# Round-0 attention output moved to the gate and hidden PSUM banks, with the tensor and vector engine order rearranged around it

A Trainium2 kernel in raw Bass, reviewed for correctness before it was run.

## The reference

~~~python
import numpy as np
import jax
import jax.numpy as jnp
def _softmax(x, axis=-1):
    return jax.nn.softmax(x, axis=axis)
def _gelu(x):
    return jax.nn.gelu(x, approximate=True)
def _silu(x):
    return jax.nn.silu(x)
def _sigmoid(x):
    return jax.nn.sigmoid(x)
def _layernorm(x, axis=-1, eps=1e-05):
    m = jnp.mean(x, axis=axis, keepdims=True)
    v = jnp.var(x, axis=axis, keepdims=True)
    return (x - m) / jnp.sqrt(v + eps)
def _scatter_add(tgt, idx, src, axis=0):
    return tgt.at[idx].add(src)
def _segment_sum(src, seg, n):
    return jax.ops.segment_sum(src, seg, n)
kernel_name = 'mk_cond_resid_d1_seqx_r4_55f2ae'
def setup_inputs(seed: int=0):
    np.random.seed(seed)
    _w = jnp.asarray
    def _rec_inputs():
        import jax
        import jax.numpy as jnp
        _rk = jax.random.key(seed)
        x = 7.22e-05 + 1 * jax.random.normal(jax.random.fold_in(_rk, 1), (128, 64, 256), jnp.float32)
        _lenS = 64 - jax.random.randint(jax.random.fold_in(_rk, 7), (128,), 0, max(1, 64 // 4) + 1, jnp.int32)
        _lenS2 = 64 - jax.random.randint(jax.random.fold_in(_rk, 8), (128,), 0, max(1, 64 // 4) + 1, jnp.int32)
        cond_256 = 0.000887014 + 1.03683 * jax.random.normal(jax.random.fold_in(_rk, 11), (128, 64), jnp.float32)
        return (x, cond_256)
    x, cond_256 = _rec_inputs()
    def _L0_cond_setup():
        import jax, jax.numpy as jnp
        import numpy as np
        D_MODEL = 256
        D_T = 64
        N_HEADS = 16
        HIDDEN = 4 * D_MODEL
        EPS = 1e-06
        def _tc_rmsnorm(x, t, gw, gb, bw, bb):
            g = (t @ gw.T + gb)[:, None, :]
            b = (t @ bw.T + bb)[:, None, :]
            inv_rms = jax.lax.rsqrt(jnp.mean(x * x, axis=-1, keepdims=True) + EPS)
            return g * x * inv_rms + b
        def _attention(x, Wq, Wk, Wv, Wo):
            B, L, D = x.shape
            H = N_HEADS
            dh = D // H
            scale = np.sqrt(dh).astype(np.float32)
            q = (x @ Wq.T).reshape(B, L, H, dh)
            k = (x @ Wk.T).reshape(B, L, H, dh)
            v = (x @ Wv.T).reshape(B, L, H, dh)
            attn = jnp.einsum('blhd,bmhd->bhlm', q, k) / scale
            p = jax.nn.softmax(attn, axis=-1)
            o = jnp.einsum('bhlm,bmhd->blhd', p, v).reshape(B, L, D)
            return o @ Wo.T
        def _swiglu(x, gate_w, hid_w, out_w):
            return jax.nn.silu(x @ gate_w.T) * (x @ hid_w.T) @ out_w.T
        key = jax.random.key(seed)
        ks = jax.random.split(key, 20)
        B, L = (8, 256)
        s_d = 1.0 / np.sqrt(D_MODEL)
        s_t = 1.0 / np.sqrt(D_T)
        s_h = 1.0 / np.sqrt(HIDDEN)
        return {'x': jax.random.normal(ks[0], (B, L, D_MODEL), jnp.float32), 't': jax.random.normal(ks[1], (B, D_T), jnp.float32), 'Wq': jax.random.normal(ks[2], (D_MODEL, D_MODEL), jnp.float32) * s_d, 'Wk': jax.random.normal(ks[3], (D_MODEL, D_MODEL), jnp.float32) * s_d, 'Wv': jax.random.normal(ks[4], (D_MODEL, D_MODEL), jnp.float32) * s_d, 'Wo': jax.random.normal(ks[5], (D_MODEL, D_MODEL), jnp.float32) * s_d, 'g1w': jax.random.normal(ks[6], (D_MODEL, D_T), jnp.float32) * s_t, 'g1b': jnp.ones((D_MODEL,), jnp.float32), 'b1w': jax.random.normal(ks[7], (D_MODEL, D_T), jnp.float32) * s_t, 'b1b': jnp.zeros((D_MODEL,), jnp.float32), 'g2w': jax.random.normal(ks[8], (D_MODEL, D_T), jnp.float32) * s_t, 'g2b': jnp.ones((D_MODEL,), jnp.float32), 'b2w': jax.random.normal(ks[9], (D_MODEL, D_T), jnp.float32) * s_t, 'b2b': jnp.zeros((D_MODEL,), jnp.float32), 'gate_w': jax.random.normal(ks[10], (HIDDEN, D_MODEL), jnp.float32) * s_d, 'hid_w': jax.random.normal(ks[11], (HIDDEN, D_MODEL), jnp.float32) * s_d, 'out_w': jax.random.normal(ks[12], (D_MODEL, HIDDEN), jnp.float32) * s_h}
    _L0_cond_all = _L0_cond_setup()
    _L0_cond_in = {k: v for k, v in _L0_cond_all.items() if k in ('Wq', 'Wk', 'Wv', 'Wo', 'g1w', 'g1b', 'b1w', 'b1b', 'g2w', 'g2b', 'b2w', 'b2b', 'gate_w', 'hid_w', 'out_w')}
    del _L0_cond_all
    return {'x': x, 'cond_256': cond_256, 'L0_cond_Wq': _L0_cond_in['Wq'], 'L0_cond_Wk': _L0_cond_in['Wk'], 'L0_cond_Wv': _L0_cond_in['Wv'], 'L0_cond_Wo': _L0_cond_in['Wo'], 'L0_cond_g1w': _L0_cond_in['g1w'], 'L0_cond_g1b': _L0_cond_in['g1b'], 'L0_cond_b1w': _L0_cond_in['b1w'], 'L0_cond_b1b': _L0_cond_in['b1b'], 'L0_cond_g2w': _L0_cond_in['g2w'], 'L0_cond_g2b': _L0_cond_in['g2b'], 'L0_cond_b2w': _L0_cond_in['b2w'], 'L0_cond_b2b': _L0_cond_in['b2b'], 'L0_cond_gate_w': _L0_cond_in['gate_w'], 'L0_cond_hid_w': _L0_cond_in['hid_w'], 'L0_cond_out_w': _L0_cond_in['out_w']}
def reference(x, cond_256, L0_cond_Wq, L0_cond_Wk, L0_cond_Wv, L0_cond_Wo, L0_cond_g1w, L0_cond_g1b, L0_cond_b1w, L0_cond_b1b, L0_cond_g2w, L0_cond_g2b, L0_cond_b2w, L0_cond_b2b, L0_cond_gate_w, L0_cond_hid_w, L0_cond_out_w):
    import jax
    import jax.numpy as jnp
    def _L0_cond_ref(x, t, Wq, Wk, Wv, Wo, g1w, g1b, b1w, b1b, g2w, g2b, b2w, b2b, gate_w, hid_w, out_w):
        import jax, jax.numpy as jnp
        import numpy as np
        D_MODEL = 256
        D_T = 64
        N_HEADS = 16
        HIDDEN = 4 * D_MODEL
        EPS = 1e-06
        def _tc_rmsnorm(x, t, gw, gb, bw, bb):
            g = (t @ gw.T + gb)[:, None, :]
            b = (t @ bw.T + bb)[:, None, :]
            inv_rms = jax.lax.rsqrt(jnp.mean(x * x, axis=-1, keepdims=True) + EPS)
            return g * x * inv_rms + b
        def _attention(x, Wq, Wk, Wv, Wo):
            B, L, D = x.shape
            H = N_HEADS
            dh = D // H
            scale = np.sqrt(dh).astype(np.float32)
            q = (x @ Wq.T).reshape(B, L, H, dh)
            k = (x @ Wk.T).reshape(B, L, H, dh)
            v = (x @ Wv.T).reshape(B, L, H, dh)
            attn = jnp.einsum('blhd,bmhd->bhlm', q, k) / scale
            p = jax.nn.softmax(attn, axis=-1)
            o = jnp.einsum('bhlm,bmhd->blhd', p, v).reshape(B, L, D)
            return o @ Wo.T
        def _swiglu(x, gate_w, hid_w, out_w):
            return jax.nn.silu(x @ gate_w.T) * (x @ hid_w.T) @ out_w.T
        x = x + _attention(_tc_rmsnorm(x, t, g1w, g1b, b1w, b1b), Wq, Wk, Wv, Wo)
        return x + _swiglu(_tc_rmsnorm(x, t, g2w, g2b, b2w, b2b), gate_w, hid_w, out_w)
    x = x + _L0_cond_ref(x, cond_256, L0_cond_Wq, L0_cond_Wk, L0_cond_Wv, L0_cond_Wo, L0_cond_g1w, L0_cond_g1b, L0_cond_b1w, L0_cond_b1b, L0_cond_g2w, L0_cond_g2b, L0_cond_b2w, L0_cond_b2b, L0_cond_gate_w, L0_cond_hid_w, L0_cond_out_w)
    return x
_drawn_inputs = setup_inputs
def setup_inputs(seed=0):
    import zlib
    import numpy as np
    out = dict(_drawn_inputs(seed))
    spreads = {'L0_cond_g1b': (1.0, 0.2),
     'L0_cond_b1b': (0.0, 0.1),
     'L0_cond_g2b': (1.0, 0.2),
     'L0_cond_b2b': (0.0, 0.1)}
    factors = {}
    for name, (base, spread) in spreads.items():
        noise = np.random.default_rng([zlib.crc32(name.encode()), seed]).standard_normal(out[name].shape)
        drawn = base * np.exp(spread * noise) if base else spread * noise
        out[name] = jnp.asarray(drawn.astype(out[name].dtype))
    for name, factor in factors.items():
        out[name] = (out[name] * factor).astype(out[name].dtype)
    return out
~~~

## The kernel before

This version passed the check below.

Parts that the change does not touch are left out, as marked.

~~~python
from contextlib import ExitStack
import concourse.bass as bass
from concourse import mybir
ALU = mybir.AluOpType
ACT = mybir.ActivationFunctionType
AX_X = mybir.AxisListType.X
F32 = mybir.dt.float32
F32R = mybir.dt.float32r
P = 128
B, L, D = 128, 64, 256
DT = 64
HEADS, DH = 16, 16
HID = 4 * D
EPS = 1e-6
SEQS = 8
TOK = SEQS * L
TILES = B // SEQS
BLK = TOK // P
CH = D // P
PAIRS = HEADS // 2
ROWS = 2 * DH
CHUNKS = HID // P
TOGETHER = P // ROWS
ROUNDS = PAIRS // TOGETHER
KEPT = 4
FILL_K, FILL_STEP = 8, 4
GATE, HIDDEN, Y, PAIR = 0, 1, 2, 4
def conditioned_block(nc, x, condT, modT, attW, gateT, hidT, outT, consts, out):
    x_t = x.rearrange("(t k s) l c -> t (s l) k c", k=BLK, s=P // L)
    out_t = out.rearrange("(t k s) l c -> t (s l) k c", k=BLK, s=P // L)
    with ExitStack() as ctx:
        def sb(name, shape, dt=F32):
            return ctx.enter_context(nc.sbuf_tensor(name, shape, dt))
        def sem(name):
            return ctx.enter_context(nc.semaphore(name))
        ps = ctx.enter_context(nc.psum_tensor("ps", [P, 8, 512], F32))
# ... lines 37 to 40 left out
        mod_bias = consts_sb[:, P + 4:]
        shared = sb("shared", [P, 4, BLK * D])
        raw = shared[:, :, :].rearrange("p (a b) n -> p a (b n)", a=2)
        att_w_hi = sb("att_w_hi", [P, 4, CH, D], F32R)
# ... lines 45 to 48 left out
        hid_w_lo = sb("hid_w_lo", [P, CH, HID], F32R)
        out_w_hi = sb("out_w_hi", [P, CHUNKS, D], F32R)
        out_w_lo = sb("out_w_lo", [P, CHUNKS, D], F32R)
        cond_sb = sb("cond_sb", [DT, B])
        result = sb("result", [P, BLK, D])
        mod_w = result[0:DT, :, :]
        mod = sb("mod", [P, 4, CH, B])
        eps = sb("eps", [P, BLK])
        minus_half = sb("minus_half", [P, BLK])
        x_in = sb("x_in", [P, BLK, D])
        ms1 = sb("ms1", [P, BLK])
        mse1 = sb("mse1", [P, BLK])
        inv1 = sb("inv1", [P, BLK])
        x_scaled1 = sb("x_scaled1", [P, BLK, D])
        xn1 = sb("xn1", [P, CH, TOK])
        xn1_hi = sb("xn1_hi", [P, CH, TOK], F32R)
        xn1_lo = sb("xn1_lo", [P, CH, TOK], F32R)
        queries = sb("queries", [P, CH, SEQS, 2, L])
        keys = sb("keys", [P, CH, TOK])
        values = sb("values", [P, BLK, D])
        row_max = sb("row_max", [P, TOGETHER, SEQS])
        probs = sb("probs", [P, TOGETHER, TOK])
# ... lines 71 to 75 left out
        attT_lo = sb("attT_lo", [P, 2, TOK], F32R)
        x_res = sb("x_res", [P, BLK, D])
        x_plus_x1 = sb("x_plus_x1", [P, BLK, D])
        x1 = shared[:, 2, :].rearrange("p (k n) -> p k n", k=BLK)
        ms2 = sb("ms2", [P, BLK])
        mse2 = sb("mse2", [P, BLK])
        inv2 = sb("inv2", [P, BLK])
        x_scaled2 = shared[:, 0, :].rearrange("p (k n) -> p k n", k=BLK)
        xn2 = shared[:, 1, :].rearrange("p (c n) -> p c n", c=CH)
        xn2_hi = sb("xn2_hi", [P, CH, TOK], F32R)
# ... lines 86 to 101 left out
        score_mm, max_done, shift_done, exp_done, summed, recip_done, divided, probsT_mm, probsT_done = map(
            sem, ["score_mm", "max_done", "shift_done", "exp_done", "summed", "recip_done", "divided", "probsT_mm",
                  "probsT_done"])
        pv_mm, attT_first, attT_done = map(sem, ["pv_mm", "attT_first", "attT_done"])
        attT_hi_done, attT_lo_done, proj_mm, x1_done, sum_done = map(
            sem, ["attT_hi_done", "attT_lo_done", "proj_mm", "x1_done", "sum_done"])
        ms2_done, mse2_done, inv2_done, scaled2, scaled2_rest = map(
            sem, ["ms2_done", "mse2_done", "inv2_done", "scaled2", "scaled2_rest"])
        xT2_done, gained2, xn2_first, xn2_second, xn2_hi_done, xn2_lo_first, xn2_lo_second = map(
            sem, ["xT2_done", "gained2", "xn2_first", "xn2_second", "xn2_hi_done", "xn2_lo_first", "xn2_lo_second"])
        gate_mm, hid_mm, tanh_done, silu_done, h_done, h_hi_done, h_lo_done, down_mm, result_done = map(
            sem, ["gate_mm", "hid_mm", "tanh_done", "silu_done", "h_done", "h_hi_done", "h_lo_done",
                  "down_mm", "result_done"])
        def wait(eng, semaphore, count):
            if not isinstance(count, int) or count > 0:
                eng.wait_ge(semaphore, count)
        def over_tiles(eng, iteration):
            iteration(0, attend=True, mlp=False, finish=False, ahead=True)
            iteration(1, attend=True, mlp=True, finish=False, ahead=True)
            with eng.Fori(2, TILES - 1) as t:
                iteration(t, attend=True, mlp=True, finish=True, ahead=True)
            iteration(TILES - 1, attend=True, mlp=True, finish=True, ahead=False)
            iteration(TILES, attend=False, mlp=True, finish=True, ahead=False)
            iteration(TILES + 1, attend=False, mlp=False, finish=True, ahead=False)
        def alone(t):
            return isinstance(t, int) and t == 0
        def bank_of(p):
            return PAIR + p % TOGETHER
        def heads_of(r, head):
            return ps[:, PAIR + 2 * r:PAIR + 2 * r + 2, :].rearrange(
                "p s (k h q) -> p (s k) h q", h=2, q=L)[:, :, head, :]
        block = ctx.enter_context(nc.Block())
        @block.sync
        def _(sp):
            sp.dma_start(x_in[:, :, :], x_t[0]).then_inc(x_loaded, 16)
            sp.dma_start(mod_w, modT).then_inc(mod_in, 16)
            sp.dma_start(raw[:, 0, :], attW).then_inc(att_w_in, 16)
            sp.dma_start(raw[:, 1, :].rearrange("p (c n) -> p c n", c=CH),
                         gateT.rearrange("(c p) n -> p c n", p=P)).then_inc(gate_w_in, 16)
            sp.wait_ge(w_split, 2)
            sp.dma_start(raw[:, 0, :].rearrange("p (c n) -> p c n", c=CH),
                         hidT.rearrange("(c p) n -> p c n", p=P)).then_inc(hid_w_in, 16)
            sp.wait_ge(w_split, 3)
            sp.dma_start(raw[:, 1, :].rearrange("p (j n) -> p j n", j=CHUNKS),
                         outT.rearrange("(j p) n -> p j n", p=P)).then_inc(out_w_in, 16)
            def iteration(t, attend, mlp, finish, ahead):
                if finish and (attend or mlp):
                    sp.wait_ge(result_done, 2 * (t - 1))
                    sp.dma_start(out_t[t - 2], result[:, :, :]).then_inc(stored, 16)
                if finish and not (attend or mlp):
                    for half in range(2):
                        blocks = slice(2 * half, 2 * half + 2)
                        sp.wait_ge(result_done, 2 * (t - 1) - 1 + half)
                        sp.dma_start(out_t[t - 2, :, blocks, :], result[:, blocks, :]).then_inc(stored, 16)
                if ahead:
                    sp.wait_ge(x_res_done, t + 1)
                    sp.wait_ge(scaled1, t + 1)
# ... lines 159 to 162 left out
        def _(pool):
# ... lines 164 to 177 left out
            def low_norm2(u):
                pool.wait_ge(xn2_hi_done, CH * u + 1)
                wait(pool, hid_mm, CHUNKS * u)
                nc.gpsimd.tensor_tensor(xn2_lo[:, 0, :], xn2[:, 0, :], xn2_hi[:, 0, :].bitcast(F32),
                                        ALU.subtract).then_inc(xn2_lo_first, 1)
            def low_hidden(u, j):
                pool.wait_ge(h_hi_done, CHUNKS * u + j + 1)
                wait(pool, down_mm, CHUNKS * u + j - KEPT + 1)
                nc.gpsimd.tensor_tensor(h_lo[:, j % KEPT, :], h[:, j % 2, :], h_hi[:, j % KEPT, :].bitcast(F32),
                                        ALU.subtract).then_inc(h_lo_done, 1)
# ... lines 188 to 256 left out
        def _(act):
# ... lines 258 to 265 left out
            def mean_squares(u, src, ready, counts, squares, transposed, ms, ms_done):
                wait(act, transposed, CH * u)
                for k in range(BLK):
                    if k % 2 == 0:
                        act.wait_ge(ready, counts[k // 2])
# ... lines 271 to 290 left out
            def high_norm2(u, c):
                act.wait_ge((xn2_first, xn2_second)[c], u + 1)
                wait(act, hid_mm, CHUNKS * u)
                nc.scalar.copy(xn2_hi[:, c, :], xn2[:, c, :]).then_inc(xn2_hi_done, 1)
            def first_keys(u):
                act.wait_ge(k_mm, CH * u + 1)
                nc.scalar.copy(keys[:, 0, :], ps[:, PAIR, :]).then_inc(k_act_done, 1)
            def first_queries(u):
                act.wait_ge(q_mm, CH * u + 1)
# ... lines 300 to 304 left out
            def first_values(u):
                act.wait_ge(v_mm, 2 * u + 1)
                wait(act, pv_mm, ROUNDS * u)
                nc.scalar.copy(values[:, 0:2, :], ps[:, PAIR, :].rearrange("p (k n) -> p k n", k=2)
                               ).then_inc(v_act_done, 1)
            def tanh(u, j):
                act.wait_ge(gate_mm, CHUNKS * u + j + 1)
                wait(act, h_done, CHUNKS * u + j)
                nc.scalar.activation(act_g[:, :], ps[:, GATE, :], ACT.Tanh, scale=0.5).then_inc(tanh_done, 1)
            def high_hidden(u, j):
                act.wait_ge(h_done, CHUNKS * u + j + 1)
                wait(act, down_mm, CHUNKS * u + j - KEPT + 1)
                nc.scalar.copy(h_hi[:, j % KEPT, :], h[:, j % 2, :]).then_inc(h_hi_done, 1)
            def exp(t, p):
# ... lines 319 to 321 left out
            def keep_transposed(t, p):
                act.wait_ge(probsT_mm, PAIRS * t + p + 1)
                wait(act, pv_mm, ROUNDS * t + p // TOGETHER)
                nc.scalar.copy(probsT[:, p % TOGETHER, :], ps[:, bank_of(p), :]).then_inc(probsT_done, 1)
            def first_heads(t, r):
                act.wait_ge(pv_mm, ROUNDS * t + r + 1)
                wait(act, attT_lo_done, ROUNDS * t + r)
                nc.scalar.activation(attT.rearrange("p (b q) -> p b q", q=L),
                                     heads_of(r, 0), ACT.Copy, scale=own_head[:, 0:1]).then_inc(attT_first, 1)
            def high_attention(t, r):
                act.wait_ge(attT_done, ROUNDS * t + r + 1)
                wait(act, proj_mm, 2 * t)
                nc.scalar.copy(attT_hi[:, r, :].rearrange("p (k s q) -> p s k q", s=2, q=L),
# ... lines 335 to 451 left out
        def _(dve):
# ... lines 453 to 481 left out
            def low_norm2(u):
                dve.wait_ge(xn2_hi_done, CH * u + 2)
                wait(dve, hid_mm, CHUNKS * u)
                nc.vector.tensor_tensor(xn2_lo[:, 1, :], xn2[:, 1, :], xn2_hi[:, 1, :].bitcast(F32),
                                        ALU.subtract).then_inc(xn2_lo_second, 1)
            def second_keys(u):
                dve.wait_ge(k_mm, CH * u + 2)
                nc.vector.tensor_copy(keys[:, 1, :], ps[:, PAIR + 1, :]).then_inc(k_dve_done, 1)
            def second_queries(u):
                dve.wait_ge(q_mm, CH * u + 2)
                for head in range(2):
                    last = nc.vector.tensor_scalar(
                        queries[:, 1, :, head, :], ps[:, GATE + 1, :].rearrange("p (b q) -> p b q", q=L),
                        head_mask[:, head:head + 1], None, ALU.mult)
                last.then_inc(q_dve_done, 1)
            def second_values(u):
                dve.wait_ge(v_mm, 2 * u + 2)
                wait(dve, pv_mm, ROUNDS * u)
                nc.vector.tensor_copy(values[:, 2:4, :], ps[:, PAIR + 1, :].rearrange("p (k n) -> p k n", k=2)
                                      ).then_inc(v_dve_done, 1)
            def row_maxima(t, p):
                dve.wait_ge(score_mm, ROUNDS * t + p // TOGETHER + 1)
                nc.vector.tensor_reduce(row_max[:, p % TOGETHER, :],
                                        ps[:, bank_of(p), :].rearrange("p (b k) -> p b k", k=L),
# ... lines 506 to 513 left out
            def reciprocals(t, p):
# ... lines 515 to 520 left out
                nc.vector.reciprocal(recip[:, p % TOGETHER, :], sums[:, p % TOGETHER, :]).then_inc(recip_done, 1)
            def second_heads(t, r):
                dve.wait_ge(attT_first, ROUNDS * t + r + 1)
                dst = attT.rearrange("p (b q) -> p b q", q=L)
                nc.vector.scalar_tensor_tensor(dst, heads_of(r, 1), own_head[:, 1:2], dst,
                                               ALU.mult, ALU.add).then_inc(attT_done, 1)
            def low_attention(t, r):
                dve.wait_ge(attT_hi_done, ROUNDS * t + r + 1)
                wait(dve, proj_mm, 2 * t)
                by_seq = "p (k s q) -> p s k q"
                for seq in range(2):
                    last = nc.vector.tensor_tensor(
                        attT_lo[:, r, :].rearrange(by_seq, s=2, q=L)[:, seq, :, :],
                        attT.rearrange("p (s k q) -> p s k q", s=2, q=L)[:, seq, :, :],
                        attT_hi[:, r, :].rearrange(by_seq, s=2, q=L)[:, seq, :, :].bitcast(F32), ALU.subtract)
                last.then_inc(attT_lo_done, 1)
            def silu(u, j):
                dve.wait_ge(tanh_done, CHUNKS * u + j + 1)
                nc.vector.scalar_tensor_tensor(act_g[:, :], act_g[:, :], 1.0, ps[:, GATE, :],
                                               ALU.add, ALU.mult).then_inc(silu_done, 1)
            def hidden(u, j):
                dve.wait_ge(silu_done, CHUNKS * u + j + 1)
                dve.wait_ge(hid_mm, CHUNKS * u + j + 1)
                wait(dve, h_lo_done, CHUNKS * u + j - 1)
                nc.vector.scalar_tensor_tensor(h[:, j % 2, :], act_g[:, :], 0.5, ps[:, HIDDEN, :],
                                               ALU.mult, ALU.mult).then_inc(h_done, 1)
            def results(u):
                dve.wait_ge(down_mm, CHUNKS * (u + 1))
                dve.wait_ge(sum_done, u + 1)
                wait(dve, stored, 16 * u)
# ... lines 551 to 554 left out
            def add_biases(norm):
                dve.wait_ge(consts_in, 16)
                dve.wait_ge(mod_mm, 2 * CH * (norm + 1))
                for m in (2 * norm, 2 * norm + 1):
                    for c in range(CH):
                        at = ((m % 2) * CH + c) * B
                        nc.vector.tensor_scalar(mod[:, m, c, :], ps[:, Y + norm, at:at + B],
                                                mod_bias[:, m * CH + c:m * CH + c + 1], None,
                                                ALU.add).then_inc(mod_done, 1)
                dve.wait_ge(mod_done, 2 * CH * (norm + 1))
            add_biases(0)
            scale_rows(0, x_in, inv1, inv1_done, x_scaled1, xT1_done, scaled1)
            first_norm1(0, PAIR)
            for c in range(CH):
                dve.wait_ge(xn1_hi_done, c + 1)
# ... lines 570 to 581 left out
            def first_residual(t):
                wait(dve, sum_done, t)
                wait(dve, ms2_done, t)
                if isinstance(t, int) and t == 0:
                    dve.wait_ge(w_split, 5)
                dve.wait_ge(x_res_done, t + 1)
                for half in range(2):
                    dve.wait_ge(proj_mm, 2 * t + half + 1)
                    nc.vector.tensor_tensor(x1[:, 2 * half:2 * half + 2, :],
                                            ps[:, PAIR + 2 + half, :].rearrange("p (k n) -> p k n", k=2),
                                            x_res[:, 2 * half:2 * half + 2, :], ALU.add).then_inc(x1_done, 1)
            def iteration(t, attend, mlp, finish, ahead):
# ... lines 594 to 607 left out
                    reciprocals(t, 0)
                if mlp:
                    silu(t - 1, 1)
                if attend:
                    row_maxima(t, 3)
                if mlp:
                    hidden(t - 1, 1)
                if attend:
                    shift(t, 2)
                    shift(t, 3)
                if mlp:
                    silu(t - 1, 2)
                if attend:
                    reciprocals(t, 1)
                if mlp:
                    hidden(t - 1, 2)
                if attend:
                    reciprocals(t, 2)
                if mlp:
                    silu(t - 1, 3)
                    hidden(t - 1, 3)
                if attend:
                    reciprocals(t, 3)
                if mlp:
                    silu(t - 1, 4)
                    hidden(t - 1, 4)
                    silu(t - 1, 5)
                if attend:
                    second_heads(t, 0)
                if ahead:
                    scale_rows(t + 1, x_in, inv1, inv1_done, x_scaled1, xT1_done, scaled1)
                if mlp:
                    hidden(t - 1, 5)
                if attend:
                    row_maxima(t, 4)
                    shift(t, 4)
                if ahead:
                    first_norm1(t + 1, GATE)
                if attend:
                    row_maxima(t, 5)
                    reciprocals(t, 4)
                    shift(t, 5)
                    row_maxima(t, 6)
                    shift(t, 6)
                    row_maxima(t, 7)
                    reciprocals(t, 5)
                    reciprocals(t, 6)
                    shift(t, 7)
                if mlp:
                    silu(t - 1, 6)
                if attend:
                    reciprocals(t, 7)
                    low_attention(t, 0)
                if mlp:
                    hidden(t - 1, 6)
                if ahead:
                    second_queries(t + 1)
                if attend:
                    second_heads(t, 1)
                    low_attention(t, 1)
                if ahead:
                    second_keys(t + 1)
# ... lines 670 to 681 left out
            over_tiles(dve, iteration)
        @block.tensor
        def _(pe):
            def three_passes(dst, a_hi, a_lo, b_hi, b_lo, first, last, skip=False):
                nc.tensor.matmul(dst, a_hi, b_hi, start=first, stop=False, skip_group_check=skip)
                nc.tensor.matmul(dst, a_hi, b_lo, start=False, stop=False, skip_group_check=skip)
                return nc.tensor.matmul(dst, a_lo, b_hi, start=False, stop=last, skip_group_check=skip)
            def transpose_norm1(u, c, bank):
                pe.wait_ge(scaled1, u + 1)
                for k in range(BLK):
                    last = nc.tensor.transpose(ps[:, bank, k * P:(k + 1) * P],
                                               x_scaled1[:, k, c * P:(c + 1) * P], ident)
                last.then_inc(xT1_done, 1)
            def transpose_norm2(u, c):
                pe.wait_ge(scaled2, u + 1)
                pe.wait_ge(scaled2_rest, u + 1)
                pe.wait_ge(x1_done, 2 * u + 2)
                for k in range(BLK):
                    last = nc.tensor.transpose(ps[:, PAIR + 2 + c, k * P:(k + 1) * P],
                                               x_scaled2[:, k, c * P:(c + 1) * P], ident)
                last.then_inc(xT2_done, 1)
            def channel_major(m, c, dst):
                w = slice(c * P, (c + 1) * P)
                for i in range(CH):
                    nc.tensor.matmul(dst, att_w_hi[:, m, i, w], xn1_hi[:, i, :], start=i == 0, stop=False)
                    nc.tensor.matmul(dst, att_w_lo[:, m, i, w], xn1_hi[:, i, :], start=False, stop=False)
                for i in range(CH):
                    last = nc.tensor.matmul(dst, att_w_hi[:, m, i, w], xn1_lo[:, i, :], start=False, stop=i == CH - 1)
                return last
            def keep_clock_up(products, bank=Y + 1):
                for n in range(products):
                    nc.tensor.matmul(ps[:, bank, :], att_w_hi[:, 0, 0, 0:P],
                                     att_w_hi[:, 1, :, :].rearrange("p c n -> p (c n)"), start=True, stop=True)
            def project_k(u, c):
                pe.wait_ge(xn1_lo_done, CH * u + CH)
                wait(pe, probsT_done, PAIRS * (u - 1) + TOGETHER + c + 1)
                channel_major(1, c, ps[:, PAIR + c, :]).then_inc(k_mm, 1)
            def project_q(u, c):
                pe.wait_ge(xn1_lo_done, CH * u + CH)
                wait(pe, (silu_done, h_done)[c], CHUNKS * (u - 1) - 1)
                channel_major(0, c, ps[:, GATE + c, :]).then_inc(q_mm, 1)
            def project_v(u, half, probs_of=None):
                pe.wait_ge((k_act_done, k_dve_done)[half], u + 1)
                for k in (2 * half, 2 * half + 1):
                    tok = slice(k * P, (k + 1) * P)
                    for i in range(CH):
                        if probs_of is not None and k % 2 == 1 and i == CH - 1:
                            wait_for_probs(probs_of, 1)
                        last = three_passes(ps[:, PAIR + k // 2, (k % 2) * D:(k % 2) * D + D],
                                            xn1_hi[:, i, tok], xn1_lo[:, i, tok],
                                            att_w_hi[:, 2, i, :], att_w_lo[:, 2, i, :], i == 0, i == CH - 1)
                last.then_inc(v_mm, 1)
            def scores(t, r):
                if r == 0:
                    pe.wait_ge(k_act_done, t + 1)
                    pe.wait_ge(k_dve_done, t + 1)
                    pe.wait_ge(q_act_done, t + 1)
                    pe.wait_ge(q_dve_done, t + 1)
                    pe.wait_ge(v_act_done, t + 1)
                    pe.wait_ge(v_dve_done, t + 1)
                    wait(pe, gained2, t)
                    wait(pe, xn2_second, t)
                else:
                    pe.wait_ge(attT_done, ROUNDS * t + r)
                for b in range(SEQS):
                    tok = slice(b * L, (b + 1) * L)
                    for g in range(TOGETHER):
                        rows = slice(g * ROWS, g * ROWS + ROWS)
                        last = nc.tensor.matmul(ps[:, bank_of(g), tok],
                                                queries[rows, r, b, :, :].rearrange("p h q -> p (h q)"),
                                                keys[rows, r, tok], start=True, stop=True)
                last.then_inc(score_mm, 1)
            def transpose_probs(t, p):
                pe.wait_ge(divided, PAIRS * t + p + 1)
                for k in range(BLK):
                    last = nc.tensor.transpose(ps[:, bank_of(p), k * P:(k + 1) * P],
                                               probs[:, p % TOGETHER, k * P:(k + 1) * P], ident)
                last.then_inc(probsT_mm, 1)
            def wait_for_probs(t, r):
                pe.wait_ge(probsT_done, PAIRS * t + TOGETHER * (r + 1))
            def values_probs(t, r):
                for k in range(BLK):
                    tok = slice(k * P, (k + 1) * P)
                    for seq in range(2):
                        rows = slice(seq * L, seq * L + L)
                        for g in range(TOGETHER):
                            chans = slice((TOGETHER * r + g) * ROWS, (TOGETHER * r + g + 1) * ROWS)
                            last = nc.tensor.matmul(ps[g * ROWS:(g + 1) * ROWS, PAIR + 2 * r + seq, tok],
                                                    values[rows, k, chans], probsT[rows, g, tok],
                                                    start=True, stop=True)
                last.then_inc(pv_mm, 1)
            def gate(u, j, probs_of=None):
                wait(pe, silu_done, CHUNKS * u + j)
                if j == 0:
                    pe.wait_ge(xn2_hi_done, CH * u + CH)
                w = slice(j * P, (j + 1) * P)
                for i in range(CH):
                    nc.tensor.matmul(ps[:, GATE, :], gate_w_hi[:, i, w], xn2_hi[:, i, :], start=i == 0, stop=False)
                    nc.tensor.matmul(ps[:, GATE, :], gate_w_lo[:, i, w], xn2_hi[:, i, :], start=False, stop=False)
                if j == 0:
                    pe.wait_ge(xn2_lo_first, u + 1)
                    pe.wait_ge(xn2_lo_second, u + 1)
                for i in range(CH):
                    if probs_of is not None and i == CH - 1:
                        wait_for_probs(probs_of, 0)
                    last = nc.tensor.matmul(ps[:, GATE, :], gate_w_hi[:, i, w], xn2_lo[:, i, :], start=False,
                                            stop=i == CH - 1)
                last.then_inc(gate_mm, 1)
            def hid(u, j):
                wait(pe, h_done, CHUNKS * u + j)
                w = slice(j * P, (j + 1) * P)
                for i in range(CH):
                    nc.tensor.matmul(ps[:, HIDDEN, :], hid_w_hi[:, i, w], xn2_hi[:, i, :], start=i == 0, stop=False)
                    nc.tensor.matmul(ps[:, HIDDEN, :], hid_w_lo[:, i, w], xn2_hi[:, i, :], start=False, stop=False)
                for i in range(CH):
                    last = nc.tensor.matmul(ps[:, HIDDEN, :], hid_w_hi[:, i, w], xn2_lo[:, i, :], start=False,
                                            stop=i == CH - 1)
                last.then_inc(hid_mm, 1)
            def gate_hidden(u, j):
                gate(u, j)
                hid(u, j)
            def down(u, j):
                pe.wait_ge(h_lo_done, CHUNKS * u + j + 1)
                if j == 0:
                    wait(pe, result_done, 2 * u)
                for k in range(BLK):
                    tok = slice(k * P, (k + 1) * P)
                    last = three_passes(ps[:, Y + k // 2, (k % 2) * D:(k % 2) * D + D],
                                        h_hi[:, j % KEPT, tok], h_lo[:, j % KEPT, tok],
                                        out_w_hi[:, j, :], out_w_lo[:, j, :],
                                        j == 0 and k % 2 == 0, j == CHUNKS - 1, skip=True)
                last.then_inc(down_mm, 1)
            def gains_and_shifts(norm):
                for m in (2 * norm, 2 * norm + 1):
                    for c in range(CH):
                        at = ((m % 2) * CH + c) * B
                        nc.tensor.matmul(ps[:, Y + norm, at:at + B], mod_w[:, m, c * P:(c + 1) * P], cond_sb[:, :],
                                         start=True, stop=True).then_inc(mod_mm, 1)
            pe.wait_ge(mod_in, 2 * 16)
            gains_and_shifts(0)
            pe.wait_ge(consts_in, 16)
            for c in range(CH):
                transpose_norm1(0, c, PAIR + c)
            gains_and_shifts(1)
            pe.wait_ge(w_hi_done, 1)
            keep_clock_up(FILL_K, HIDDEN)
            pe.wait_ge(w_split, 1)
            for c in range(CH):
                project_k(0, c)
            for c in range(CH):
                project_q(0, c)
            pe.wait_ge(w_split, 2)
            for half in range(2):
                project_v(0, half)
            def project_out(t):
                pe.wait_ge(attT_lo_done, ROUNDS * t + ROUNDS)
                for k in range(BLK):
                    tok = slice(k * P, (k + 1) * P)
                    for c in range(CH):
                        last = three_passes(ps[:, PAIR + 2 + k // 2, (k % 2) * D:(k % 2) * D + D],
                                            attT_hi[:, c, tok], attT_lo[:, c, tok],
                                            att_w_hi[:, 3, c, :], att_w_lo[:, 3, c, :], c == 0, c == CH - 1)
                    if k % 2:
                        last.then_inc(proj_mm, 1)
            def iteration(t, attend, mlp, finish, ahead):
                u = t - 1
                filled = isinstance(t, int) and t == 0
                if filled:
                    pe.wait_ge(mod_done, 4 * CH)
                if attend:
                    scores(t, 0)
                if mlp and isinstance(t, int) and t == 1:
                    pe.wait_ge(w_split, 5)
                if mlp:
                    gate(u, 0)
                    hid(u, 0)
                    gate(u, 1)
                    hid(u, 1)
                    down(u, 0)
                    gate(u, 2)
                if filled:
                    keep_clock_up(FILL_STEP)
                if attend:
                    transpose_probs(t, 0)
                if mlp:
                    hid(u, 2)
                    gate(u, 3)
                    hid(u, 3)
                if filled:
                    keep_clock_up(FILL_STEP)
                if attend:
                    transpose_probs(t, 1)
                if mlp:
                    gate(u, 4)
                if filled:
                    keep_clock_up(FILL_STEP)
                if attend:
                    transpose_probs(t, 2)
                if mlp:
                    hid(u, 4)
                if filled:
                    keep_clock_up(FILL_STEP)
                if attend:
                    transpose_probs(t, 3)
                if filled:
                    keep_clock_up(FILL_STEP)
                if mlp:
                    gate(u, 5, probs_of=t if attend else None)
                elif attend:
                    wait_for_probs(t, 0)
                if attend:
                    values_probs(t, 0)
                if mlp:
                    hid(u, 5)
                if filled:
                    keep_clock_up(FILL_STEP)
                if attend:
                    scores(t, 1)
                if ahead:
                    if mlp:
                        pe.wait_ge(h_done, CHUNKS * u + 6)
                    for c in range(CH):
                        transpose_norm1(t + 1, c, GATE + c)
                if mlp:
                    down(u, 1)
                    down(u, 2)
                    if ahead:
                        pe.wait_ge(gained1, t + 2)
                    gate(u, 6)
                    down(u, 3)
                if attend:
                    transpose_probs(t, 4)
                if mlp:
                    if ahead:
                        pe.wait_ge(xn1_second, t + 2)
                    hid(u, 6)
                    down(u, 4)
                if ahead:
                    project_k(t + 1, 0)
                    project_q(t + 1, 0)
                if attend:
                    transpose_probs(t, 5)
                    transpose_probs(t, 6)
                if ahead:
                    project_q(t + 1, 1)
                if attend:
                    transpose_probs(t, 7)
                if ahead:
                    project_v(t + 1, 0, probs_of=t)
                elif attend:
                    wait_for_probs(t, 1)
                if attend:
                    values_probs(t, 1)
                if mlp:
                    if ahead:
                        pe.wait_ge(q_act_done, t + 2)
                    gate(u, 7)
                if ahead:
                    project_k(t + 1, 1)
                if attend:
                    project_out(t)
                if mlp:
                    if ahead:
                        pe.wait_ge(q_dve_done, t + 2)
                    hid(u, 7)
                    down(u, 5)
                if ahead:
                    project_v(t + 1, 1)
# ... lines 950 to 952 left out
                if mlp:
                    down(u, 6)
                    down(u, 7)
            over_tiles(pe, iteration)
_NAMES = ["x", "condT", "modT", "attT", "gateT", "hidT", "outT", "consts"]
def kernel(**inputs):
# ... lines 959 to 975 left out
    for name in _NAMES:
        v = np.ascontiguousarray(laid[name])
        arrays[f"in_{name}"] = v
        args.append(nc.dram_tensor(f"in_{name}", v.shape, mybir.dt.from_np(v.dtype), kind="ExternalInput").ap())
    args.append(nc.dram_tensor("out_0", (B, L, D), F32, kind="ExternalOutput").ap())
    conditioned_block(nc, *args)
    r = run_bass_kernel_spmd(nc, [arrays], core_ids=[0])
    return r.results[0]["out_0"]
~~~

## The change

The change removes the tensor engine's stall between the first round's values product and the second round's scores. Round 0 of `values_probs` now writes banks 0 and 1 (`GATE`, `HIDDEN`) instead of 4 and 5, so `scores(t, 1)` can reuse banks 4 to 7 without waiting for the heads to be read. `hid(u, 5)`, `down(u, 1)` and `down(u, 2)` move ahead of the values product to cover the wait for the transposed probabilities. The `attT_done` wait moves to the next writers of banks 0 and 1, and the vector engine runs `second_heads(t, 0)` after `hidden(t - 1, 5)`.

~~~diff
--- before.py
+++ after.py
@@ -126,10 +126,13 @@
         def alone(t):
             return isinstance(t, int) and t == 0
         def bank_of(p):
             return PAIR + p % TOGETHER
+        def attention_bank(r):
+            return (GATE, PAIR + 2)[r]
         def heads_of(r, head):
-            return ps[:, PAIR + 2 * r:PAIR + 2 * r + 2, :].rearrange(
+            first = attention_bank(r)
+            return ps[:, first:first + 2, :].rearrange(
                 "p s (k h q) -> p (s k) h q", h=2, q=L)[:, :, head, :]
         block = ctx.enter_context(nc.Block())
         @block.sync
         def _(sp):
@@ -631,15 +634,14 @@
                 if mlp:
                     silu(t - 1, 4)
                     hidden(t - 1, 4)
                     silu(t - 1, 5)
+                if ahead:
+                    scale_rows(t + 1, x_in, inv1, inv1_done, x_scaled1, xT1_done, scaled1)
+                if mlp:
+                    hidden(t - 1, 5)
                 if attend:
                     second_heads(t, 0)
-                if ahead:
-                    scale_rows(t + 1, x_in, inv1, inv1_done, x_scaled1, xT1_done, scaled1)
-                if mlp:
-                    hidden(t - 1, 5)
-                if attend:
                     row_maxima(t, 4)
                     shift(t, 4)
                 if ahead:
                     first_norm1(t + 1, GATE)
@@ -740,10 +742,8 @@
                     pe.wait_ge(v_act_done, t + 1)
                     pe.wait_ge(v_dve_done, t + 1)
                     wait(pe, gained2, t)
                     wait(pe, xn2_second, t)
-                else:
-                    pe.wait_ge(attT_done, ROUNDS * t + r)
                 for b in range(SEQS):
                     tok = slice(b * L, (b + 1) * L)
                     for g in range(TOGETHER):
                         rows = slice(g * ROWS, g * ROWS + ROWS)
@@ -765,13 +765,13 @@
                     for seq in range(2):
                         rows = slice(seq * L, seq * L + L)
                         for g in range(TOGETHER):
                             chans = slice((TOGETHER * r + g) * ROWS, (TOGETHER * r + g + 1) * ROWS)
-                            last = nc.tensor.matmul(ps[g * ROWS:(g + 1) * ROWS, PAIR + 2 * r + seq, tok],
+                            last = nc.tensor.matmul(ps[g * ROWS:(g + 1) * ROWS, attention_bank(r) + seq, tok],
                                                     values[rows, k, chans], probsT[rows, g, tok],
                                                     start=True, stop=True)
                 last.then_inc(pv_mm, 1)
-            def gate(u, j, probs_of=None):
+            def gate(u, j):
                 wait(pe, silu_done, CHUNKS * u + j)
                 if j == 0:
                     pe.wait_ge(xn2_hi_done, CH * u + CH)
                 w = slice(j * P, (j + 1) * P)
@@ -781,10 +781,8 @@
                 if j == 0:
                     pe.wait_ge(xn2_lo_first, u + 1)
                     pe.wait_ge(xn2_lo_second, u + 1)
                 for i in range(CH):
-                    if probs_of is not None and i == CH - 1:
-                        wait_for_probs(probs_of, 0)
                     last = nc.tensor.matmul(ps[:, GATE, :], gate_w_hi[:, i, w], xn2_lo[:, i, :], start=False,
                                             stop=i == CH - 1)
                 last.then_inc(gate_mm, 1)
             def hid(u, j):
@@ -799,14 +797,17 @@
                 last.then_inc(hid_mm, 1)
             def gate_hidden(u, j):
                 gate(u, j)
                 hid(u, j)
-            def down(u, j):
+            def down(u, j, probs_of=None):
                 pe.wait_ge(h_lo_done, CHUNKS * u + j + 1)
                 if j == 0:
                     wait(pe, result_done, 2 * u)
                 for k in range(BLK):
                     tok = slice(k * P, (k + 1) * P)
+                    if probs_of is not None and k == BLK - 1:
+                        pe.wait_ge(h_done, CHUNKS * u + 6)
+                        wait_for_probs(probs_of, 0)
                     last = three_passes(ps[:, Y + k // 2, (k % 2) * D:(k % 2) * D + D],
                                         h_hi[:, j % KEPT, tok], h_lo[:, j % KEPT, tok],
                                         out_w_hi[:, j, :], out_w_lo[:, j, :],
                                         j == 0 and k % 2 == 0, j == CHUNKS - 1, skip=True)
@@ -885,31 +886,29 @@
                     transpose_probs(t, 3)
                 if filled:
                     keep_clock_up(FILL_STEP)
                 if mlp:
-                    gate(u, 5, probs_of=t if attend else None)
+                    gate(u, 5)
+                    hid(u, 5)
+                    down(u, 1)
+                    down(u, 2, probs_of=t if attend else None)
                 elif attend:
                     wait_for_probs(t, 0)
                 if attend:
                     values_probs(t, 0)
-                if mlp:
-                    hid(u, 5)
-                if filled:
-                    keep_clock_up(FILL_STEP)
-                if attend:
                     scores(t, 1)
-                if ahead:
-                    if mlp:
-                        pe.wait_ge(h_done, CHUNKS * u + 6)
+                if mlp:
+                    down(u, 3)
+                if ahead:
+                    pe.wait_ge(attT_done, ROUNDS * t + 1)
                     for c in range(CH):
                         transpose_norm1(t + 1, c, GATE + c)
                 if mlp:
-                    down(u, 1)
-                    down(u, 2)
                     if ahead:
                         pe.wait_ge(gained1, t + 2)
+                    elif attend:
+                        pe.wait_ge(attT_done, ROUNDS * t + 1)
                     gate(u, 6)
-                    down(u, 3)
                 if attend:
                     transpose_probs(t, 4)
                 if mlp:
                     if ahead:
~~~

## The check

The check is the build for the chip, then a run in the instruction-level simulator with its race detector on. The run must end, and the outputs must be finite and agree with the reference within bounds. The ways it can end:

A. it passes
B. a data race: two accesses to the same memory (SBUF, PSUM or DRAM) that nothing orders, a PSUM bank conflict among them
C. a semaphore race: a wait that different increments can meet, or an increment or clear that is not ordered with a wait and can change what the wait sees
D. deadlock or hang: instructions wait on each other for ever, whether the build finds the cycle, the simulator stops, or the run times out
E. NaN or inf turns up in an output or on the way
F. wrong values: finite, but they differ from the reference by more than the check allows
G. a read of memory that was never written or still holds another tile's data, or an access out of bounds
H. the build refuses the kernel: no space, an operand or instruction that the hardware rules do not allow, or a check of the builder such as low-precision accumulation
I. the chip stops the program with an error

## The review, before the run

**Banks 0 and 1 before `values_probs(t, 0)`.** With the MLP running, they hold `gate(u, 5)` and `hid(u, 5)`. Their readers are `tanh` and `silu` (bank 0) and `hidden` (bank 1). `down(u, 2, probs_of=t)` executes `pe.wait_ge(h_done, CHUNKS * u + 6)` at `k == BLK - 1`. The sixth `h_done` is `hidden(u, 5)`, which waits on `silu_done`, which waits on `tanh_done`, so all three readers are finished. At t = 0 the last contents are `project_q(0, c)`. `scores(0, 0)` already waits for `q_act_done` and `q_dve_done`. Safe.

**Banks 0 and 1 after it.** The readers are `first_heads` on the scalar engine and `second_heads` on the vector engine, chained by `attT_first`. `attT_done` rises once per round, so `ROUNDS * t + 1` means exactly round 0.
- With `ahead`, the next writer is `transpose_norm1`, behind the new wait.
- At t = TILES-1 it is `gate(u, 6)`, behind `elif attend`; `hid(u, 6)` comes later.
- At t = TILES nothing attends, and `probs_of` is None.

Only `scores(t, 1)` (banks 4-7) and `down(u, 3)` (banks 2-3) lie between. Safe.

**Banks 4 to 7.** `scores(t, 1)` overwrites transposed probabilities 0 to 3. `wait_for_probs(t, 0)` demands `probsT_done >= 8t + 4`, so the scalar engine's copies are done. It runs inside `down(u, 2)`, or in the `elif attend` arm at t = 0. The dropped `attT_done` wait protected banks 4 and 5 only from the old head reads, and those reads are now in 0 and 1. Round 1 stays in 6 and 7 behind `wait_for_probs(t, 1)`.

**Bank collisions in the array.** The two `seq` row tiles still write different banks, `attention_bank(r) + seq`. `scores(t, 1)` follows at once but writes other banks. The gate and hidden groups are closed before `start=True` reaches their banks.

**SBUF reuse.** `probsT` is protected by `pv_mm` in `keep_transposed`. `attT` is protected by `attT_lo_done` in `first_heads`. `queries` and `keys` are rewritten after `project_q` and `project_k`, which follow `scores(t, 1)` in tensor order. `h_hi`/`h_lo` slots keep their `down_mm` counts, and the downs only move earlier.

**Deadlock.** The new edge is that `pv_mm = 2t + 1` needs `hidden(u, 5)`.
- On the vector engine `hidden(t - 1, 5)` now precedes `second_heads(t, 0)`; the old order would have closed a cycle.
- `hidden(u, 5)` needs `h_lo_done >= 8u + 4`, hence chunk 3's high and low parts. Those slots need no down of this tile (3 - 4 + 1 = 0).
- `down(u, 1)` and `down(u, 2)` need `8u + 2` and `8u + 3`, which is weaker.
- `scale_rows(t + 1)` precedes `hidden(u, 5)`. It needs `inv1_done` and two earlier norm-1 transposes, which were issued in iteration t-1.

**Least trusted place.** The scalar engine's iteration order is not shown. It must issue `tanh(u, 5)`, `high_hidden(u, 3)` and the mean squares of tile t+1 before `first_heads(t, 0)`. The GpSimd work leading to `inv1` must not sit behind anything that follows it.

The old vector order makes this likely: `silu(t - 1, 5)`, `second_heads(t, 0)` and `scale_rows(t + 1)` stood side by side. An order with `tanh` 5 or the mean squares after `first_heads` would have stalled the vector engine in the previous version. `hidden(u, 3)` is also issued before `reciprocals(t, 3)`, well ahead of the round-0 product.

**Shapes and numerics.** `heads_of` slices `0:2` or `6:8`, the same shape and stride as before. Operands and arithmetic are unchanged. Dropping one `keep_clock_up` removes only discarded products.

Chances: A 0.80, B 0.05, C 0.01, D 0.10, E 0.01, F 0.01, G 0.01, H 0.01, I 0.00.

Forecast: A

## The result

The version passed the check.

## An earlier try

An earlier version of this change deadlocked:

~~~text
DeadlockException: Deadlock detected!
simulate(): machine quiescent with 6 timeline(s) still parked — deadlock:
  core 0 I-1554: parked on SemWait { wait: SyncWait { sync_type: semaphore, id: 144, ant_name: Some("attT_first"), wait_mode: sem_ge_imm, wait_value: Some(3), wait_reg: None }, receive_overhead_ns: 7 }
  core 0 I-1556: parked on DeviceAcquire { device: Engine { engine: DVE, component: WAIT_STAGE }, role: OTHER, parts: DeviceParts { mask: 65535, mode: 0 } }
  core 0 I-179: parked on SemWait { wait: SyncWait { sync_type: semaphore, id: 123, ant_name: Some("xn1_hi_done"), wait_mode: sem_ge_imm, wait_value: Some(5), wait_reg: None }, receive_overhead_ns: 8 }
  core 0 I-2735: parked on SemWait { wait: SyncWait { sync_type: semaphore, id: 167, ant_name: Some("h_done"), wait_mode: sem_ge_imm, wait_value: Some(6), wait_reg: None }, receive_overhead_ns: 12 }
  core 0 I-4313: parked on SemWait { wait: SyncWait { sync_type: semaphore, id: 171, ant_name: Some("result_done"), wait_mode: sem_ge_reg, wait_value: None, wait_reg: Some("SP_tmp_73") }, receive_overhead_ns: 0 }
[cut]
~~~

From that version to this one:

~~~diff
--- before.py
+++ after.py
@@ -629,25 +629,24 @@
                 if mlp:
                     silu(t - 1, 3)
                     hidden(t - 1, 3)
                 if attend:
                     reciprocals(t, 3)
                 if mlp:
                     silu(t - 1, 4)
                     hidden(t - 1, 4)
                     silu(t - 1, 5)
+                if ahead:
+                    scale_rows(t + 1, x_in, inv1, inv1_done, x_scaled1, xT1_done, scaled1)
+                if mlp:
+                    hidden(t - 1, 5)
                 if attend:
                     second_heads(t, 0)
-                if ahead:
-                    scale_rows(t + 1, x_in, inv1, inv1_done, x_scaled1, xT1_done, scaled1)
-                if mlp:
-                    hidden(t - 1, 5)
-                if attend:
                     row_maxima(t, 4)
                     shift(t, 4)
                 if ahead:
                     first_norm1(t + 1, GATE)
                 if attend:
                     row_maxima(t, 5)
                     reciprocals(t, 4)
                     shift(t, 5)
                     row_maxima(t, 6)
~~~

## Which parts matter

Each of these was run through the same check:

- the change without its part at lines 642 to 745 (from `row_maxima(t, 4)`) of the kernel before: deadlocked ("DeadlockException: Deadlock detected! / simulate(): machine quiescent with 43 timeline(s) still parked — deadlock: /   core 0 I-136: parked on SemWait { wait: SyncWait { sync_type: semaphore, id: 123, ant_name: Some("xn1_hi_done"), wait_mode: sem_ge_imm, wait_value: Some(3), wait_reg: None }, receive_overhead_ns: 8 }")
- the change without its part at lines 894 to 911 (from `if mlp:`) of the kernel before: failed with a data race ("PsumBankConflict: PSUM bank conflict (core 0): PE WRITE(ps) and the earlier Activation READ(ps) both use PSUM bank 0, partitions 0-31, and nothing orders them: the earlier instruction is Activation instruction #40 and engine PE is only synchronized with Activation instructions through #39. Two engines may not access one 2048-byte PSUM bank within the same 32-partition quadrant at the same time, reads included and whether or not their bytes overlap (here partitions 0-127 on Activation and 0-127 on PE): the bank is one single-ported RAM per partition and t")

## Why

The change holds because each new use of banks 0 and 1 has a wait before it and a wait after it, and because the vector engine's order was turned to match.

**Before the product.** `values_probs(t, 0)` overwrites what `gate(u, 5)` and `hid(u, 5)` left. In `down`, at `k == BLK - 1`, the tensor engine runs `pe.wait_ge(h_done, CHUNKS * u + 6)`. The sixth `h_done` comes from `hidden(u, 5)`, which follows `silu` and `tanh` of chunk 5, so all three readers are finished. At t = 0 the old contents are the projected queries, and `scores(0, 0)` already waits for `q_act_done` and `q_dve_done`.

**That wait needs the vector order.** In the earlier try, vector code order was `silu(t - 1, 5)`, `second_heads(t, 0)`, `scale_rows`, `hidden(t - 1, 5)`. Tensor code order was `down(u, 2, probs_of=t ...)`, then `values_probs(t, 0)`.
- `second_heads` waited for `attT_first`. That count comes from `first_heads`, which waits for `pv_mm`.
- `pv_mm` comes from `values_probs`, which stood behind the tensor engine's wait for `h_done`.
- `h_done` had to come from `hidden(t - 1, 5)`, which stood behind `second_heads`.

The printed numbers fit t = 1: `attT_first` 3 is 2·1 + 0 + 1, and `h_done` 6 is 8·0 + 6. The engine of the `h_done` waiter is not printed, and 6 is also what `high_hidden(0, 5)` would ask for. The cycle itself follows from code order. The only difference from that try to this version is that `scale_rows` and `hidden(t - 1, 5)` now precede `second_heads(t, 0)`.

**After the product.** `first_heads` and `second_heads` read banks 0 and 1. The next writer with `ahead` is `transpose_norm1`, now behind `pe.wait_ge(attT_done, ROUNDS * t + 1)`. The run without the part at lines 894 to 911 failed with a tensor write against an earlier scalar-engine read of bank 0. With that part out, no `attT_done` wait stands between the product and `transpose_norm1`, since the one in `scores` is gone as well. Bank 0 points to t = 0, where no MLP work intervenes; on a later trip the repeated `hid(u, 5)` would write bank 1 first. This is inferred, not printed. That run also repeated `hid(u, 5)`, `down(u, 1)` and `down(u, 2)`, so it is not a one-line test of the wait.

**Banks 4 to 7.** `scores(t, 1)` may drop its wait because round 0's heads no longer sit in banks 4 and 5. The transposed probabilities there are copied out before `wait_for_probs(t, 0)` passes, at `probsT_done` 8t + 4.

**Not settled.** The run without lines 642 to 745 deadlocked with `xn1_hi_done` short of 3, which looks like work for tile 1 and so iteration 0. The exact edit is not printed. If it removed the relocated `second_heads(t, 0)`, `attT_done` could never reach 1, which fits. If it only restored the old wait in `scores`, the printed lines show no cycle. The `elif attend` wait at t = TILES - 1 was not removed by itself (not run). The scalar and GpSimd orders are not printed; the pass shows only that they do not close a cycle.

## On a chip

No chip run is shown. By the Trainium skill's page "PSUM — Partial Sum Buffer", two engines in one bank and quadrant at once raise an error and mostly corrupt data, so the `attT_done` and `h_done` waits matter on silicon as well. Whether the removed stall and the dropped `keep_clock_up` make the kernel faster or slower is settled by nothing shown.

## The review in hindsight

The forecast was right. The deciding step was the deadlock paragraph: "On the vector engine `hidden(t - 1, 5)` now precedes `second_heads(t, 0)`; the old order would have closed a cycle." The earlier try is that old order, and it deadlocked. The review also named the `attT_done` wait before `transpose_norm1` as the guard of banks 0 and 1; the run without lines 894 to 911 raced on bank 0.

One argument was weaker than it read. The review supported the unseen scalar order with "would have stalled the vector engine in the previous version". A stall is not a deadlock. Before the change `pv_mm` did not depend on `hidden(u, 5)`, so by the printed lines `tanh` 5 or the mean squares could have stood behind `first_heads` in the old version without closing a cycle (not run). After the change that order would have closed a cycle. The review treated this as likelihood and left 0.10 on deadlock, which was fair; the pass, not the argument, closed it.

## What to carry to other kernels

When a result moves to another PSUM bank, list the last accesses to that bank by the other engines before the new use and the next accesses after it on every path, reads included, and check that a wait orders each side; the bank 0 conflict above came from a version that lacked the second. A wait added in front of a producer also adds an edge from every instruction ahead of the awaited one in its engine's queue. Follow that queue back and check that none of those instructions needs the producer, as `second_heads` did in the earlier try. A previous version that passed proves nothing about an edge that did not exist there.
